# A change to a kernel

A Trainium2 kernel in raw Bass. Each change is traced through the code before it is run; then its result is given, and at the end why.

## The inputs

From the reference program:

~~~python
kernel_name = 'mk_gnn_preln_d2_gnn_r64_96c50f'
~~~

The reference program's inputs, by name, type and shape:

~~~text
x: float32 [50000, 128]
src: int32 [12500]
dst: int32 [12500]
edge_attr_128: float32 [12500, 128]
edge_weight1: float32 [12500, 1]
L0_gnn_W_in: float32 [128, 128]
L0_gnn_b_in: float32 [128]
L0_gnn_Wq: float32 [2, 128, 128]
L0_gnn_bq: float32 [2, 128]
L0_gnn_Wk: float32 [2, 128, 128]
L0_gnn_bk: float32 [2, 128]
L0_gnn_Wv: float32 [2, 128, 128]
L0_gnn_bv: float32 [2, 128]
L0_gnn_We: float32 [2, 1, 128]
L0_gnn_Wskip: float32 [2, 128, 128]
L0_gnn_bskip: float32 [2, 128]
L0_gnn_Wbeta: float32 [2, 384, 1]
L0_gnn_bn_gamma: float32 [2, 128]
L0_gnn_bn_beta: float32 [2, 128]
L1_gnn_u: float32 [64, 128]
L1_gnn_W1a: float32 [256, 256]
L1_gnn_b1a: float32 [256]
L1_gnn_W1b: float32 [256, 128]
L1_gnn_b1b: float32 [128]
L1_gnn_W2a: float32 [384, 256]
L1_gnn_b2a: float32 [256]
L1_gnn_W2b: float32 [256, 128]
L1_gnn_b2b: float32 [128]
~~~

## The kernel

This version passes the check below. Parts that the changes do not touch are left out, as marked.

~~~python
from collections import namedtuple
from contextlib import ExitStack, contextmanager
import concourse.bass as bass
from concourse import mybir
ALU = mybir.AluOpType
ACT = mybir.ActivationFunctionType
F32 = mybir.dt.float32
I32 = mybir.dt.int32
NODES, EDGES, D, HEADS, LAYERS = 50000, 12500, 128, 4, 2
HD = D // HEADS
TILE, TILES = 125, 4
CH = TILE * TILES
# ... lines 13 to 22 left out
def made(k):
    return k + AHEAD + 1
# ... lines 25 to 46 left out
def phase(nc, name, also=()):
# ... lines 48 to 56 left out
    with ExitStack() as ctx:
        yield Group(
            sb=lambda n, s, d=F32: ctx.enter_context(nc.sbuf_tensor(f"{name}_{n}", s, d)),
            ps=lambda n, s=(128, 512): ctx.enter_context(nc.psum_tensor(f"{name}_{n}", list(s), F32)),
# ... lines 61 to 68 left out
def hold(sp, seen, sem, value):
    sp.wait_ge(sem, value)
# ... lines 71 to 88 left out
def by_tile(ps):
    return ps[:, 0:CH].rearrange("f (j p) -> f j p", j=TILES)
def in_order(t, ordered):
    return t.rearrange("f (p j) -> f j p", j=TILES) if ordered else t.rearrange("f (j p) -> f j p", j=TILES)
def prepare(nc, a, w, scratch, early):
    with phase(nc, "prep") as ph, nc.Block() as block:
# ... lines 95 to 108 left out
        ps = ph.ps("small")
        psg = ph.ps("gate")
        n_loads = []
        @block.sync
        def _(sp):
# ... lines 114 to 117 left out
            for l in range(LAYERS):
                load(w.Wskip[:, l], a["L0_gnn_Wskip"][l])
            load(w2u[:], a["L1_gnn_W2a"][256:384])
            for l in range(LAYERS):
                load(w.Wq[:, l], a["L0_gnn_Wq"][l])
                load(w.Wk[:, l], a["L0_gnn_Wk"][l])
                load(w.Wv[:, l], a["L0_gnn_Wv"][l])
# ... lines 125 to 136 left out
        def _(act):
# ... lines 138 to 142 left out
            with nc.allow_non_contiguous_dma(reason="one word a partition"):
# ... lines 144 to 147 left out
                load(w.bskip[:], a["L0_gnn_bskip"].rearrange("l f -> f l"))
# ... lines 149 to 153 left out
                for name, t in (("bq", w.bq), ("bk", w.bk), ("bv", w.bv),
# ... lines 155 to 157 left out
                load(w.b1a[:], a["L1_gnn_b1a"].rearrange("(h f) -> f h", h=2))
                load(w.b1b[:], a["L1_gnn_b1b"].rearrange("(f o) -> f o", o=1))
            load(w.We[:], a["L0_gnn_We"].rearrange("l o f -> o l f"))
# ... lines 161 to 163 left out
        def _(pool):
            pool.memset(win[:], -1).then_inc(pool_made, 1)
            pool.memset(ones[:], 1.0).then_inc(ones_made, 1)
            pool.memset(w.ident[:], 0.0).then_inc(ones_made, 1)
            pool.memset(w.heads[:], 0.0).then_inc(ones_made, 1)
            pool.memset(w.blocks[:], 0.0).then_inc(ones_made, 1)
# ... lines 170 to 173 left out
            pool.affine_select(out=w.ident[:], in_=w.ident[:], compare_op=ALU.not_equal, fill=1.0, base=0,
# ... lines 175 to 177 left out
        def _(dve):
            n = 0
            def after(ins):
                nonlocal n
                n += 1
                ins.then_inc(dve_made, 1)
                dve.wait_ge(dve_made, n)
            dve.wait_ge(dst_loaded, 48)
            dve.tensor_tensor(cont[:], win[:, 1:CH + 2], win[:, 0:CH + 1], ALU.is_equal).then_inc(flags_made, 1)
            dve.wait_ge(loaded, all_loaded)
            dve.wait_ge(ones_made, 8)
            for h in range(HEADS):
                dve.memset(w.heads[h * HD:(h + 1) * HD, h * HD + 31:h * HD + 32], float(HD) ** -0.5)
                dve.memset(w.blocks[h * HD:(h + 1) * HD, h * HD:(h + 1) * HD], 1.0)
            for l in range(LAYERS):
                after(dve.tensor_tensor(gate_cols[:, l, 0:1], beta3[:, l, 0:1], beta3[:, l, 2:3], ALU.add))
                after(dve.tensor_tensor(gate_cols[:, l, 1:2], beta3[:, l, 1:2], beta3[:, l, 2:3], ALU.subtract))
                after(dve.tensor_scalar(w.gate_out[:, l], ones[:], gate_cols[:, l, 0:1], None, ALU.mult))
                after(dve.tensor_scalar(gate_x[:, l], ones[:], gate_cols[:, l, 1:2], None, ALU.mult))
            dve.wait_ge(pe_made, 1)
            after(dve.tensor_copy(wskipT[:].rearrange("p l f -> p (l f)"), ps[:, 0:LAYERS * D]))
# ... lines 199 to 205 stand in the diff
            after(dve.tensor_scalar(endi[:], lifted[:], float(NOWHERE), None, ALU.add))
            dve.sem_inc(dve_made, 99 - n)
        @block.tensor
        def _(pe):
            pe.wait_ge(loaded, all_loaded)
            pe.wait_ge(ones_made, 8)
            for l in range(LAYERS):
                last = pe.transpose(ps[:, l * D:(l + 1) * D], w.Wskip[:, l], w.ident[:])
            last.then_inc(pe_made, 1)
            pe.wait_ge(dve_made, 4 * LAYERS + 1)
            for l in range(LAYERS):
                pe.matmul(psg[:, l * D:(l + 1) * D], wskipT[:, l], gate_x[:, l], start=True, stop=True)
                pe.matmul(psg[:, LAYERS * D + l:LAYERS * D + l + 1], gate_x[:, l], w.bskip[:, l:l + 1], start=True, stop=True)
            for h in range(2):
                last = pe.matmul(psg[:, 300 + h:301 + h], w2u[:, h * 128:(h + 1) * 128], ucol[:], start=True, stop=True)
            last.then_inc(pe_made, 1)
def norm_stats(dve, x, st, stats_made):
    for j in range(x.shape[1]):
# ... lines 224 to 236 left out
def norm_relu(act, xn, x, rstd, nb, sem):
    for j in range(x.shape[1]):
        last = act.activation(xn[:, j], x[:, j], ACT.Relu, bias=nb[:, j:j + 1], scale=rstd[:, j:j + 1])
    last.then_inc(sem, 1)
def to_T(pe, ps, rows, ident, sem):
    for j in range(TILES):
        last = pe.transpose(ps[:, j * TILE:(j + 1) * TILE], rows[:, j], ident[0:TILE, 0:TILE])
    last.then_inc(sem, 1)
def to_rows(pe, ps, t, ident, ordered, sem):
    for j in range(TILES):
        last = pe.transpose(ps[0:TILE, j * D:(j + 1) * D], tile_cols(t, j, ordered), ident[:])
    last.then_inc(sem, 1)
def first_layer_in(nc, a, w, scratch, early, edge):
    U, X, DST, SRC, HALF = 6, 18, 4, 5, TILES // 2
    chunks = NCHUNK + 2 * ECHUNK
    rounds = chunks // U
    with phase(nc, "first", (early.written, early.flagged)) as ph:
# ... lines 254 to 260 left out
        h0, sig = ph.sb("h0", [128, 2, CH]), ph.sb("sig", [128, 2, CH])
        h1, y = ph.sb("h1", [128, DST, CH]), ph.sb("y", [128, SRC, CH])
        cont, ywn = ph.sb("cont", [128, 2, CH]), ph.sb("ywn", [128, CH])
        psT, psW, psX, psZ = ([ph.ps(f"{n}{s}") for s in range(2)] for n in ("psT", "psW", "psX", "psZ"))
# ... lines 265 to 268 left out
        names = "stats rstd nb xn xn2 xT h0 w_in h1 xz sig y ystats ywn"
# ... lines 270 to 275 left out
        def h1_of(k):
            q, r = k % U, k // U
            return h1[:, q] if q < DST else (edge.hd if q == DST else edge.hs)[:, r]
# ... lines 279 to 281 left out
        with nc.Block() as block:
            @block.sync
            def _(sp):
# ... lines 285 to 290 left out
                def load_index(k):
# ... lines 292 to 320 left out
                steps(chunks, [(-6, load_index), (0, load), (3, store_x), (11, load_flags), (17, store_h), (20, store_y)])
# ... lines 322 to 328 left out
            def _(pool):
# ... lines 330 to 344 left out
                steps(chunks, [(0, fetch)])
            @block.vector
            def _(dve):
                n = 0
                def after(ins):
                    nonlocal n
                    n += 1
                    ins.then_inc(root_step, 1)
                    dve.wait_ge(root_step, n)
# ... lines 354 to 382 left out
                def make_xn(k):
                    q, s = k % U, k // U % 2
                    dve.wait_ge(m.nb, made(k // U))
                    dve.wait_ge(m.xT, made(k - 2))
# ... lines 387 to 390 left out
                def make_y(k):
# ... lines 392 to 394 left out
                    dve.wait_ge(m.sig, kept(k))
                    dve.wait_ge(m.ystats, kept(k, U))
                    dve.wait_ge(y_stored[q], 16 * (k // U) + 16)
                    dve.scalar_tensor_tensor(out=y[:, q], in0=psX[k % 2][:, 0:CH], scalar=w.bskip[:, 0:1],
                                             in1=sig[:, k % 2], op0=ALU.add, op1=ALU.mult).then_inc(m.y, 1)
                def ystats(k):
# ... lines 401 to 403 left out
                    if q < DST:
                        dve.wait_ge(m.y, kept(k))
                        i = 4 * r + q
                        dve.bn_stats(w.ystats[:, i * 6:i * 6 + 6], y[:, q]).then_inc(m.ystats, 1)
# ... lines 408 to 410 left out
                    dve.wait_ge(m.ystats, kept(k, 1))
                    dve.scalar_tensor_tensor(out=ywn[:], in0=cont[:, r % 2], scalar=-1.0, in1=y[:, q], op0=ALU.add, op1=ALU.mult).then_inc(m.ywn, 1)
                    dve.wait_ge(m.ywn, made(r))
                    dve.bn_stats(w.wends[:, r * 6:r * 6 + 6], ywn[:]).then_inc(m.ystats, 1)
                steps(chunks, [(12, make_xn), (2, stats), (19, make_y), (20, ystats), (3, guess_root), (4, newton(0)), (5, newton(1)), (6, newton(2))])
            @block.tensor
            def _(pe):
                def turn(k):
# ... lines 419 to 421 left out
                    to_T(pe, psT[k % 2], xn[:, k % 2], w.ident, m.xT)
# ... lines 423 to 426 left out
                def skip(k):
# ... lines 428 to 433 left out
                    pe.matmul(psX[k % 2][:, 0:CH], w.Wskip[:, 0], h1_of(k), start=True, stop=True).then_inc(m.xz, 1)
                steps(chunks, [(13, turn), (15, first), (17, skip)])
            @block.scalar
            def _(act):
                def make_xn(k):
                    act.wait_ge(m.nb, made(k // U))
                    act.wait_ge(m.xT, made(k - 2))
                    q, s = k % U, k // U % 2
                    for j in range(HALF, TILES):
                        i = q * TILES + j
                        last = act.activation(xn[:, k % 2, j], x[:, k % X, j], ACT.Identity, bias=nb[:, s, i:i + 1], scale=rstd[:, s, i:i + 1])
                    last.then_inc(m.xn, 1)
                def make_h0(k):
                    act.wait_ge(m.xT, made(k))
# ... lines 448 to 452 left out
                def make_h1(k):
                    q = k % U
                    act.wait_ge(m.w_in, made(k))
                    if q < DST:
                        act.wait_ge(m.xz, kept(k, U))
# ... lines 458 to 460 left out
                    act.activation(h1_of(k), psW[k % 2][:, 0:CH], ACT.Relu, bias=w.b_in[:, 0:1]).then_inc(m.h1, 1)
                def make_sig(k):
                    if k % U == SRC:
                        return
                    act.wait_ge(m.xz, kept(k))
                    act.wait_ge(m.y, kept(k, 2))
                    act.activation(sig[:, k % 2], psZ[k % 2][:, 0:CH], ACT.Sigmoid, bias=w.gate_b[:, 0:1]).then_inc(m.sig, 1)
                steps(chunks, [(14, make_h0), (16, make_h1), (12, make_xn), (18, make_sig)])
def batch_norm_params(nc, w, l):
    with phase(nc, f"bn{l}") as ph, nc.Block() as block:
# ... lines 471 to 477 left out
        def _(dve):
            n = 0
            def after(ins):
                nonlocal n
                n += 1
                ins.then_inc(done, 1)
                dve.wait_ge(done, n)
            after(dve.bn_aggr(agg[:, 0], w.ystats[:]))
# ... lines 486 to 489 left out
            after(dve.tensor_tensor(tmp[:, 0:1], agg[:, 1, 0:1], agg[:, 2, 0:1], ALU.subtract))
            after(dve.scalar_tensor_tensor(out=tmp[:, 1:2], in0=tmp[:, 0:1], scalar=ratio, in1=agg[:, 0, 0:1], op0=ALU.mult, op1=ALU.add))
            after(dve.tensor_tensor(tmp[:, 2:3], sq[:, 2:3], sq[:, 1:2], ALU.subtract))
            after(dve.scalar_tensor_tensor(out=tmp[:, 3:4], in0=tmp[:, 2:3], scalar=ratio, in1=sq[:, 0:1], op0=ALU.mult, op1=ALU.add))
            after(dve.tensor_tensor(tmp[:, 4:5], tmp[:, 1:2], tmp[:, 1:2], ALU.mult))
            after(dve.tensor_tensor(tmp[:, 5:6], tmp[:, 3:4], tmp[:, 4:5], ALU.subtract))
# ... lines 496 to 500 left out
            after(dve.tensor_tensor(w.bn[:, 1:2], w.beta[:, l:l + 1], tmp[:, 6:7], ALU.subtract))
# ... lines 502 to 505 left out
def dense_second(nc, a, w, scratch, edge):
    U = 8
    with phase(nc, "second") as ph:
# ... lines 509 to 513 left out
        psR, psE, psXe, psZe = ph.ps("psR"), ph.ps("psE"), ph.ps("psXe"), ph.ps("psZe")
        psX = [ph.ps(f"psX{s}") for s in range(2)]
        psZ = [ph.ps(f"psZ{s}") for s in range(2)]
# ... lines 517 to 522 left out
        m = Group(**{n: ph.stage(n + "_made") for n in "si row bn h2 turned rows xz sig y ystats".split()})
        eyw, econt, eyb = (ph.sb(n, [128, 2, CH]) for n in ("eyw", "econt", "eyb"))
        eact = ph.sb("eact", [128, CH])
        hd, yd = edge.hd, edge.hs
        erows = ph.sb("erows", [TILE, 2, TILES, D])
        e_loaded, erows_stored = ph.loaded("e_loaded", 2), ph.stored("erows_stored", 2)
        e = Group(**{n: ph.stage(f"edge_{n}_made") for n in "yb bn bnw hn hw turned rows xz sig yw2 ywn ywstats init".split()})
# ... lines 530 to 536 left out
        with nc.Block() as block:
# ... lines 538 to 570 left out
            def _(act):
                def bn(k, q, r):
                    act.wait_ge(y_loaded[q // 2], 16 * r + 16)
                    act.activation(yin[:, q], yin[:, q], ACT.Relu, bias=w.bn[:, 1:2], scale=w.bn[:, 0:1]).then_inc(m.bn, 1)
# ... lines 575 to 579 left out
                def make_sig(k, q, r):
                    act.wait_ge(m.xz, made(k))
                    act.wait_ge(m.ystats, made(k - 8))
                    act.wait_ge(y_stored[k // 2 % 4], 16 * (k // 8) + 16)
                    act.activation(y[:, k % 8], psZ[q % 2][:, 0:CH], ACT.Sigmoid, bias=w.gate_b[:, 1:2]).then_inc(m.sig, 1)
                def edges_bn(c, s, r):
# ... lines 586 to 588 left out
                    act.activation(eact[:], eyb[:, s], ACT.Relu, bias=w.bn[:, 1:2], scale=w.bn[:, 0:1]).then_inc(e.bn, 1)
                    act.activation(eyw[:, s], eyw[:, s], ACT.Relu, bias=w.bn[:, 1:2], scale=w.bn[:, 0:1]).then_inc(e.bnw, 1)
                def edges_sig(c, s, r):
                    act.wait_ge(e.turned, made(c))
                    act.wait_ge(erows_stored[s], 32 * r + 16)
                    act.copy(flat(erows, s), psE[0:TILE]).then_inc(e.rows, 1)
                    act.wait_ge(e.xz, made(c))
                    act.activation(eyw[:, s], psZe[:, 0:CH], ACT.Sigmoid, bias=w.gate_b[:, 1:2]).then_inc(e.sig, 1)
# ... lines 597 to 607 left out
            def _(dve):
# ... lines 609 to 614 left out
                def make_h2(k, q, r):
                    dve.wait_ge(m.bn, made(k))
                    dve.wait_ge(h_loaded[q // 2], 16 * r + 16)
                    dve.wait_ge(m.xz, made(k - 4))
                    dve.wait_ge(m.turned, made(k - 4))
                    dve.tensor_tensor(h2[:, q % 4], yin[:, q], hin[:, q], ALU.add).then_inc(m.h2, 1)
                def make_y(k, q, r):
                    dve.wait_ge(m.sig, made(k))
                    dve.scalar_tensor_tensor(out=y[:, k % 8], in0=psX[q % 2][:, 0:CH], scalar=w.bskip[:, 1:2],
                                             in1=y[:, k % 8], op0=ALU.add, op1=ALU.mult).then_inc(m.y, 1)
                def ystats(k, q, r):
                    dve.wait_ge(m.y, made(k))
                    dve.bn_stats(w.ystats[:, k * 6:k * 6 + 6], y[:, k % 8]).then_inc(m.ystats, 1)
                def spread(c, s, r):
                    dve.wait_ge(e_loaded[s], 32 * r + 32)
                    dve.wait_ge(e.yb, made(c - 1))
                    dve.wait_ge(e.bn, made(c - 2))
                    dve.tensor_tensor_scan(eyb[:, s, ::-1], econt[:, s, ::-1], yd[:, at(c), ::-1], eyb[:, 1 - s, 0:1],
                                           ALU.mult, ALU.subtract).then_inc(e.yb, 1)
                def edges_h(c, s, r):
                    dve.wait_ge(e.bnw, made(c))
                    dve.tensor_tensor(eyw[:, s], eyw[:, s], hd[:, at(c)], ALU.add).then_inc(e.hw, 1)
                    dve.wait_ge(e.bn, made(c))
                    dve.wait_ge(e.hw, made(c))
                    dve.tensor_tensor(hd[:, at(c)], eact[:], hd[:, at(c)], ALU.add).then_inc(e.hn, 1)
                def edges_y(c, s, r):
                    dve.wait_ge(e.sig, made(c))
                    dve.scalar_tensor_tensor(out=eyw[:, s], in0=psXe[:, 0:CH], scalar=w.bskip[:, 1:2],
# ... lines 643 to 650 left out
                unrolled(NCHUNK, U, [(0, take_index), (3, take_row), (1, make_h2), (4, make_y), (5, ystats),
                                          (2, edges(spread)), (4, edges(edges_h)), (7, edges(edges_y))])
            @block.tensor
            def _(pe):
                def turn(k, q, r):
                    pe.wait_ge(m.rows, made(k - 1))
                    to_rows(pe, psR, h2[:, q % 4], w.ident, False, m.turned)
                def skip(k, q, r):
# ... lines 659 to 661 left out
                    pe.matmul(psX[q % 2][:, 0:CH], w.Wskip[:, 1], h2[:, q % 4], start=True, stop=True).then_inc(m.xz, 1)
                def turn_edges(c, s, r):
                    pe.wait_ge(e.hn, made(c))
                    pe.wait_ge(e.rows, made(c - 1))
                    to_rows(pe, psE, hd[:, at(c)], w.ident, True, e.turned)
# ... lines 667 to 669 left out
                    pe.matmul(psXe[:, 0:CH], w.Wskip[:, 1], eyw[:, s], start=True, stop=True).then_inc(e.xz, 1)
                unrolled(NCHUNK, U, [(2, skip), (2, turn), (5, edges(turn_edges))])
def dense_last(nc, a, w, scratch, out):
    U = 8
    with phase(nc, "last") as ph:
# ... lines 675 to 688 left out
        psR = [ph.ps(f"psR{s}") for s in range(2)]
        psT, psE = ph.ps("psT"), ph.ps("psE")
        psH = [ph.ps(f"psH{h}") for h in range(2)]
        psO = [ph.ps(f"psO{s}") for s in range(2)]
# ... lines 693 to 695 left out
        names = "bn xh turned x1 x1b stats sd rstd nb xn xT g hidden hid0 hid1 o_ps o"
# ... lines 697 to 707 left out
        with nc.Block() as block:
# ... lines 709 to 742 left out
            def _(act):
                def bn(k, q, r):
                    act.wait_ge(y_loaded[q // 2], 16 * r + 16)
                    act.wait_ge(m.turned, made(k - 2))
                    act.activation(act1[:, q % 2], yin[:, q], ACT.Relu, bias=w.bn[:, 1:2], scale=w.bn[:, 0:1]).then_inc(m.bn, 1)
                def deviation(k, q, r):
                    act.wait_ge(m.stats, made(k))
                    act.wait_ge(m.rstd, made(k - 4))
                    act.activation(sd[:, q % 4], st[:, q % 4, :, 2], ACT.Sqrt, bias=w.eps[0:TILE, 0:1], scale=1.0 / D).then_inc(m.sd, 1)
                def make_xn(k, q, r):
                    act.wait_ge(m.nb, made(k))
                    act.wait_ge(m.xT, made(k - 2))
                    norm_relu(act, xn[:, q % 2], x1[:, q], rstd[:, q % 4], nb[:, q % 4], m.xn)
                def make_g(k, q, r):
                    act.wait_ge(m.xT, made(k))
                    act.wait_ge(m.hidden, made(k - 2))
                    act.activation(g[:, q % 2], psT[:, 0:CH], ACT.Identity).then_inc(m.g, 1)
                def make_hid0(k, q, r):
                    act.wait_ge(m.hidden, made(k))
                    act.wait_ge(m.o_ps, made(k - 4))
                    act.activation(hid[:, q % 4, 0], psH[0][:, 0:CH], ACT.Relu, bias=w.b2u[:, 0:1]).then_inc(m.hid0, 1)
                def edges_bn(c, s, r):
                    act.wait_ge(e_loaded[s], 64 * r + 64)
                    act.wait_ge(e.h3, made(c - 2))
                    act.activation(eact[:, s], eyn[:, s], ACT.Relu, bias=w.bn[:, 1:2], scale=w.bn_neg[:]).then_inc(e.bn, 1)
# ... lines 768 to 780 left out
            def _(dve):
# ... lines 782 to 792 left out
                def bias(k, q, r):
# ... lines 794 to 813 left out
                def edges_rows(c, s, r):
                    dve.wait_ge(e.turned, made(c))
                    dve.wait_ge(e_stored[s], 32 * r + 16)
                    dve.tensor_tensor(flat(erows, s), psE[0:TILE], flat(exd, s), ALU.add).then_inc(e.rows, 1)
                unrolled(NCHUNK, U, [(4, edges(edges_h3)), (6, edges(edges_rows)), (9, make_hid1), (4, bias), (2, make_x1), (11, make_o), (2, stats)])
            @block.tensor
            def _(pe):
                def turn(k, q, r):
                    pe.wait_ge(m.bn, made(k))
                    pe.wait_ge(m.x1, made(k - 2))
                    to_rows(pe, psR[q % 2], act1[:, q % 2], w.ident, False, m.turned)
                def turn_back(k, q, r):
                    pe.wait_ge(m.xn, made(k))
                    pe.wait_ge(m.g, made(k - 1))
                    to_T(pe, psT, xn[:, q % 2], w.ident, m.xT)
# ... lines 829 to 844 left out
                def turn_edges(c, s, r):
                    pe.wait_ge(e.h3, made(c))
                    pe.wait_ge(e.rows, made(c - 1))
                    to_rows(pe, psE, eh3[:, s], w.ident, True, e.turned)
                unrolled(NCHUNK, U, [(5, edges(turn_edges)), (1, turn), (8, hidden), (6, turn_back), (10, output)])
# ... lines 850 to 861 left out
                                bounds_check=table.shape[0] - 1, oob_is_err=False).then_inc(sem, 16)
def scatter_ends(pool, seen, table, rows, index, sem):
    pool.sem_inc(seen, 1)
    for j in range(TILES):
        pool.indirect_dma_start(table, bass.IndirectOffsetOnAxis(index[:, j:j + 1], 0), rows[:, j], None,
                                bounds_check=table.shape[0] - 1, oob_is_err=False).then_inc(sem, 16)
def steps(n, stages):
    for t in range(min(0, min(lag for lag, _ in stages)), n + max(lag for lag, _ in stages)):
        for lag, stage in stages:
            if 0 <= t - lag < n:
                stage(t - lag)
def weight_row(a, k):
    return a["edge_weight1"][k * CH:(k + 1) * CH, :].rearrange("e o -> o e")
def compact_flags(scratch):
    t = scratch.ct[0:1, 0:CH + 1]
    return bass.AP(t.tensor, t.offset, [[CH, ECHUNK], [1, CH + 1]])
def run_row(table, col0):
    return table[0:1, bass.ds(col0, CH)].to_broadcast([128, CH])
def cont_window(scratch, col0):
# ... lines 881 to 886 stand in the diff
        qs, prod = ph.sb("qs", [128, 2, CH]), ph.sb("prod", [128, 2, CH])
        sel = ph.sb("sel", [128, C, 128])
        ind = ph.sb("ind", [128, 32])
        cont = ph.sb("cont", [128, CH + 1])
        apart = ph.sb("apart", [128, CH + 1])
        hflag, tflag, hmask, tmask = (ph.sb(n, [128, CH]) for n in ("hflag", "tflag", "hmask", "tmask"))
        fwd, bwd, run, ex, wt = (ph.sb(n, [128, CH]) for n in ("fwd", "bwd", "run", "ex", "wt"))
        tr, near, through, near_mask, through_mask, zmax, zsum = (
            ph.sb(n, [128, 2, 32]) for n in ("tr", "near", "through", "near_mask", "through_mask", "zmax", "zsum"))
        run_cont = ph.sb("run_cont", [128, U, CH + 1])
        vs, pv = qs, prod
        ewb = run_cont[:, :, 0:CH]
        o, sig, dx = (ph.sb(n, [128, 2, CH]) for n in ("o", "sig", "dx"))
        yd = edge.hs
# ... lines 901 to 907 stand in the diff
        idx = ph.sb("idx", [TILE, C, TILES], I32)
        idx_loaded, moved = ph.loaded("idx_loaded", U), ph.loaded("moved", U)
        if l == 0:
            er = ph.sb("er", [TILE, C, TILES, MAPW], I32)
# ... lines 912 to 918 stand in the diff
        LAST = C - 1
        with nc.Block() as block:
            @block.sync
            def _(sp):
                ph.start(sp)
                sp.wait_ge(made_first, 1)
                for h in range(HEADS):
                    sp.dma_start(cont[32 * h:32 * h + C], compact_flags(scratch)).then_inc(win_loaded, 16)
                def load_index(k):
                    q = k % U
                    if k >= U:
                        hold(sp, ph.seen, idx_loaded[q], 16 * (k // U))
                    sp.dma_start(idx[:, k], index_slot(scratch.src_row if l else scratch.end_index, k * CH)).then_inc(idx_loaded[q], 16)
                def store_hd(k):
                    sp.dma_start(cols_of(scratch.hdT, k * CH), hd[:, k]).then_inc(hd_stored, 16)
                def load_weights_wide(k):
                    q = k % U
                    hold(sp, ph.seen, m.kj, made(k - U))
                    sp.dma_start(ewb[:, q], weight_row(a, k).to_broadcast([128, CH])).then_inc(ewb_loaded[q], 16)
                def load_weight(k):
                    q = k % U
                    hold(sp, ph.seen, m.v, made(k - U))
                    sp.dma_start(ew[:, q], weight_row(a, k)).then_inc(ew_loaded[q], 16)
                def load_cont(k):
                    q = k % U
                    hold(sp, ph.seen, m.yn, made(k - U))
# ... lines 945 to 958 stand in the diff
                    sp.wait_ge(hd_stored, 16 * C)
                    sp.wait_ge(yd_stored, 16 * C)
            @block.tensor
            def _(pe):
                def turn(k):
                    pe.wait_ge(moved[k % U], 16 * TILES * (k // U + 1))
                    pe.wait_ge(m.hs, made(k - 1))
                    to_T(pe, psT, rows[:, k % U], w.ident, m.xT)
                def query_key(k):
                    s = k % 2
                    if l == 1:
                        pe.wait_ge(m.hs, made(k))
                    pe.wait_ge(m.qs, made(k - 2))
                    pe.wait_ge(m.kj, made(k - 2))
                    pe.matmul(psQ[s][:, 0:CH], w.Wq[:, l], hd[:, k], start=True, stop=True)
                    pe.matmul(psK[s][:, 0:CH], w.Wk[:, l], hs[:, k], start=True, stop=True).then_inc(m.qk, 1)
                def score(k):
# ... lines 976 to 1002 stand in the diff
                if l == 0:
                    pool.iota(er[:], [[CH, C], [1, TILES], [0, MAPW]], base=NODES, channel_multiplier=TILES).then_inc(made_first, 1)
                    pool.wait_ge(made_first, 2)
                def fetch(k):
                    q = k % U
                    pool.wait_ge(idx_loaded[q], 16 * (k // U) + 16)
                    pool.wait_ge(m.xT, made(k - U))
                    gather(pool, ph.seen, rows[:, q], scratch.h2, idx[:, k], moved[q])
                def scatter(k):
                    q = k % U
                    pool.wait_ge(idx_loaded[q], 16 * (k // U) + 16)
                    scatter_ends(pool, ph.seen, scratch.node_map, er[:, k], idx[:, k], moved[q])
                steps(C, [(0, fetch if l else scatter)])
            @block.scalar
            def _(act):
                def source(k):
                    act.wait_ge(m.xT, made(k))
                    act.activation(by_edge(hs[:, k]), by_tile(psT), ACT.Identity).then_inc(m.hs, 1)
                def query(k):
                    act.wait_ge(m.qk, made(k))
                    act.wait_ge(m.prod, made(k - 2))
# ... lines 1024 to 1039 stand in the diff
                def after(ins):
                    nonlocal n
                    n += 1
                    ins.then_inc(compact, 1)
                    dve.wait_ge(compact, n)
                def product(k):
                    s = k % 2
                    dve.wait_ge(ewb_loaded[k % U], 16 * (k // U + 1))
                    dve.wait_ge(m.qk, made(k))
                    dve.scalar_tensor_tensor(out=kj[:, s], in0=ewb[:, k % U], scalar=w.We_col[:, l:l + 1], in1=psK[s][:, 0:CH],
                                             op0=ALU.mult, op1=ALU.add).then_inc(m.kj, 1)
                    dve.wait_ge(m.kj, made(k))
                    dve.wait_ge(m.qs, made(k))
                    dve.wait_ge(m.score, made(k - 2))
                    dve.scalar_tensor_tensor(out=prod[:, s], in0=kj[:, s], scalar=w.bk[:, l:l + 1], in1=qs[:, s],
                                             op0=ALU.add, op1=ALU.mult).then_inc(m.prod, 1)
                def across(values, z, keep, op):
                    after(dve.transpose(tr[:, 0], values[:, 0:32]))
                    after(dve.transpose(tr[:, 1], values[:, CH - 32:CH]))
# ... lines 1059 to 1065 left out
                def prepare(k):
# ... lines 1067 to 1093 left out
                    elif k == 9:
                        after(dve.tensor_tensor(ind[:], w.ident[:, 0:32], w.ident[:, 32:64], ALU.add))
                        after(dve.tensor_tensor(ind[:], ind[:], w.ident[:, 64:96], ALU.add))
                        after(dve.tensor_tensor(ind[:], ind[:], w.ident[:, 96:128], ALU.add))
                    elif 10 <= k < 15:
                        c = 5 * (k - 10)
                        after(dve.tensor_tensor(sel[:, c:c + 5], w.blocks[:].rearrange("p (o m) -> p o m", o=1).to_broadcast([128, 5, 128]),
# ... lines 1101 to 1112 left out
                steps(C, [(0, product), (0, prepare)] + [(0, count)] * l)
                score = psS[:, 0:CH]
                dve.wait_ge(m.score, made(LAST))
                if l == 1:
                    dve.wait_ge(rcnt_stored, 16)
                after(dve.tensor_tensor_scan(fwd[:], apart[:, 0:CH], score, -BIG, ALU.add, ALU.max))
                after(dve.tensor_tensor_scan(bwd[:, ::-1], apart[:, CH:0:-1], psS[:, CH - 1::-1], -BIG, ALU.add, ALU.max))
                after(dve.tensor_tensor(run[:], fwd[:], bwd[:], ALU.max))
                before, behind = across(run, zmax, through_mask, ALU.max)
                after(dve.scalar_tensor_tensor(out=run[:], in0=hmask[:], scalar=before, in1=run[:], op0=ALU.add, op1=ALU.max))
                after(dve.scalar_tensor_tensor(out=run[:], in0=tmask[:], scalar=behind, in1=run[:], op0=ALU.add, op1=ALU.max))
                dve.tensor_tensor(run[:], score, run[:], ALU.subtract).then_inc(shifted, 1)
                dve.wait_ge(exps_made, 1)
                after(dve.tensor_tensor_scan(fwd[:], cont[:, 0:CH], ex[:], 0.0, ALU.mult, ALU.add))
                after(dve.tensor_tensor_scan(bwd[:, ::-1], cont[:, CH:0:-1], ex[:, ::-1], 0.0, ALU.mult, ALU.add))
                after(dve.tensor_tensor(fwd[:], fwd[:], ex[:], ALU.subtract))
                after(dve.tensor_tensor(run[:], fwd[:], bwd[:], ALU.add))
                before, behind = across(run, zsum, through, ALU.add)
                after(dve.scalar_tensor_tensor(out=run[:], in0=hflag[:], scalar=before, in1=run[:], op0=ALU.mult, op1=ALU.add))
                after(dve.scalar_tensor_tensor(out=run[:], in0=tflag[:], scalar=behind, in1=run[:], op0=ALU.mult, op1=ALU.add))
                after(dve.reciprocal(bwd[:], run[:]))
                dve.tensor_tensor(wt[:], ex[:], bwd[:], ALU.mult).then_inc(m.weight, 1)
                def weigh(k):
# ... lines 1136 to 1145 stand in the diff
                    dve.tensor_tensor_scan(o[:, s], run_cont[:, q, 0:CH], pv[:, s], o[:, 1 - s, CH - 1:CH] if k else 0.0,
# ... lines 1147 to 1159 stand in the diff
                    dve.scalar_tensor_tensor(out=yd[:, k], in0=run_cont[:, q, 1:CH + 1], scalar=-1.0, in1=dx[:, s], op0=ALU.add, op1=ALU.mult).then_inc(m.yn, 1)
                    dve.wait_ge(m.yn, made(k))
                    dve.bn_stats(w.ends[:, k * 6:k * 6 + 6], yd[:, k]).then_inc(m.ystats, 1)
                steps(C, [(0, weigh), (0, total), (1, combine)])
def edge_last(nc, a, w, scratch, out):
    U = 4
    N2 = 2 * TILES
    with phase(nc, "elast") as ph:
        si, ends = (ph.sb(n, [TILE, U, TILES], I32) for n in ("si", "ends"))
        x = ph.sb("x", [TILE, U, N2, D])
        xb = ph.sb("xb", [TILE, U, TILES, D])
        ea = ph.sb("ea", [TILE, U, TILES, D])
        xn = ph.sb("xn", [TILE, 2, N2, D])
        st = ph.sb("st", [TILE, U, N2, 3])
        sd = ph.sb("sd", [TILE, U, N2])
        rstd, nb = ph.sb("rstd", [TILE, U, N2]), ph.sb("nb", [TILE, U, N2])
        g = ph.sb("g", [128, U, 2, CH])
        eT = ph.sb("eT", [128, 2, CH])
        cont, rcnt = ph.sb("cont", [128, U, CH]), ph.sb("rcnt", [128, U, CH])
# ... lines 1179 to 1182 left out
        psT = [ph.ps(f"psT{s}") for s in range(2)]
        psH = [ph.ps(f"psH{s}") for s in range(2)]
        psG = [ph.ps(f"psG{s}") for s in range(2)]
        psM, psO = ph.ps("psM"), ph.ps("psO")
# ... lines 1187 to 1189 left out
        names = ("xb stats sd rstd nb xn xT g eaT eT hid0 hid1 hidden psm msg tot mean "
# ... lines 1191 to 1193 left out
        with nc.Block() as block:
# ... lines 1195 to 1229 left out
            def _(dve):
# ... lines 1231 to 1237 left out
                def bias(k, q, r):
# ... lines 1239 to 1244 left out
                def half(k, q, r):
                    dve.wait_ge(m.hidden, made(k))
                    dve.wait_ge(m.psm, made(k - 2))
                    dve.tensor_scalar(hid[:, q % 2, 1], psH[1][:, 0:CH], w.b1a[:, 1:2], 0.0, ALU.add, ALU.max).then_inc(m.hid1, 1)
# ... lines 1249 to 1271 left out
                unrolled(ECHUNK, U, [(2, bias), (0, stats), (6, output), (3, add_bias), (4, total), (5, half2), (3, half)])
            @block.tensor
            def _(pe):
                def turn(k, q, r):
                    pe.wait_ge(m.xn, made(k))
                    pe.wait_ge(m.eT, made(k - 1))
                    for j in range(TILES):
                        for s in range(2):
                            last = pe.transpose(psT[s][:, j * TILE:(j + 1) * TILE], xn[:, q % 2, s * TILES + j], w.ident[0:TILE, 0:TILE])
                    last.then_inc(m.xT, 1)
# ... lines 1282 to 1296 left out
                def turn_attr(k, q, r):
                    pe.wait_ge(ea_loaded[q], 32 * r + 32)
                    pe.wait_ge(m.g, made(k))
                    for j in range(TILES):
                        last = pe.transpose(psT[0][:, j * TILE:(j + 1) * TILE], ea[:, q, j], w.ident[0:TILE, 0:TILE])
# ... lines 1302 to 1318 left out
                unrolled(ECHUNK, U, [(3, turn), (6, output), (4, message), (3, turn_attr), (5, hidden2), (3, hidden)])
            @block.scalar
            def _(act):
                def deviation(k, q, r):
                    act.wait_ge(m.stats, made(k))
                    act.wait_ge(m.rstd, made(k - U))
                    act.activation(sd[:, q], st[:, q, :, 2], ACT.Sqrt, bias=w.eps[0:TILE, 0:1], scale=1.0 / D).then_inc(m.sd, 1)
                def make_xn(k, q, r):
                    act.wait_ge(m.nb, made(k))
                    act.wait_ge(m.xT, made(k - 2))
                    norm_relu(act, xn[:, q % 2], x[:, q], rstd[:, q], nb[:, q], m.xn)
                def make_g(k, q, r):
                    act.wait_ge(m.xT, made(k))
                    act.wait_ge(m.hidden2, made(k - U))
                    act.activation(g[:, q, 0], psT[0][:, 0:CH], ACT.Identity)
                    act.activation(g[:, q, 1], psT[1][:, 0:CH], ACT.Identity).then_inc(m.g, 1)
                def make_msg(k, q, r):
                    act.wait_ge(m.psm, made(k))
                    act.wait_ge(m.tot, made(k - 2))
                    act.activation(by_edge(msg[:, q % 2]), by_tile(psM), ACT.Identity, bias=w.b1b[:, 0:1]).then_inc(m.msg, 1)
                def make_eT(k, q, r):
                    act.wait_ge(m.eaT, made(k))
                    act.wait_ge(m.hidden, made(k - 2))
                    act.activation(eT[:, q % 2], psT[0][:, 0:CH], ACT.Identity).then_inc(m.eT, 1)
                def half(k, q, r):
                    act.wait_ge(m.hidden, made(k))
                    act.wait_ge(m.psm, made(k - 2))
                    act.activation(hid[:, q % 2, 0], psH[0][:, 0:CH], ACT.Relu, bias=w.b1a[:, 0:1]).then_inc(m.hid0, 1)
                def half2(k, q, r):
                    act.wait_ge(m.hidden2, made(k))
                    act.wait_ge(m.o_ps, made(k - 2))
                    act.activation(hid2[:, q % 2, 0], psG[0][:, 0:CH], ACT.Relu, bias=w.b2u[:, 0:1]).then_inc(m.hid20, 1)
                unrolled(ECHUNK, U, [(3, make_g), (2, make_xn), (4, make_msg), (3, make_eT), (5, half2), (3, half), (1, deviation)])
def program(nc, a, out):
    dram = lambda n, s, d=F32: nc.dram_tensor(n, s, d, kind="Internal").ap()
    scratch = Group(
        ct=dram("ct", (1, EDGES + 1)), rcnt=dram("rcnt", (1, EDGES)), end_index=dram("end_index", (EDGES,), I32),
        node_map=dram("node_map", (NODES, MAPW), I32),
        src_row=dram("src_row", (EDGES,), I32),
        hT=dram("hT", (128, NODES)), yT=dram("yT", (128, NODES)),
        h2=dram("h2_rows", (NODES + EDGES, D)), x1=dram("x1_rows", (NODES + EDGES, D)),
        xd=dram("xd_rows", (EDGES, D)), x1d=dram("x1d_rows", (EDGES, D)),
        hdT=dram("hdT", (128, EDGES)), ydT=dram("ydT", (128, EDGES)),
        ywT=dram("ywT", (128, EDGES)))
    with ExitStack() as ctx:
        sb = lambda n, s, d=F32: ctx.enter_context(nc.sbuf_tensor(n, s, d))
        L = LAYERS
# ... lines 1366 to 1376 stand in the diff
            bn=sb("bn", [128, 2]), bn_neg=sb("bn_neg", [128, 1]))
        with ExitStack() as resident:
            kept = lambda n, s, d=F32: resident.enter_context(nc.sbuf_tensor(n, s, d))
            edge = Group(hd=kept("hd", [128, ECHUNK, CH]), hs=kept("hs", [128, ECHUNK, CH]))
            map_words = edge.hd[0:TILE, MAP0:ECHUNK].rearrange("p c e -> p (c e)")[:, 0:NODES // TILE * MAPW].bitcast(I32)
            with ExitStack() as opening:
                opened = lambda n, s, d: opening.enter_context(nc.sbuf_tensor(n, s, d))
                early = Group(cont=opened("flags", [ECHUNK, CH + 1], F32), endi=opened("endi", [ECHUNK, CH], I32),
                              ident_map=map_words.rearrange("p (n w) -> p n w", w=MAPW),
                              written=nc.alloc_semaphore("maps_written"), flagged=nc.alloc_semaphore("flags_written"))
                prepare(nc, a, w, scratch, early)
                first_layer_in(nc, a, w, scratch, early, edge)
            attention(nc, a, w, scratch, 0, edge)
            batch_norm_params(nc, w, 0)
            dense_second(nc, a, w, scratch, edge)
            attention(nc, a, w, scratch, 1, edge)
        batch_norm_params(nc, w, 1)
        dense_last(nc, a, w, scratch, out)
        edge_last(nc, a, w, scratch, out)
# ... lines 1396 to 1413 left out
~~~

## The check

Each version is built for the chip and then run in the instruction-level simulator with its race detector on. The run must end, and the outputs must be finite and agree with the reference within bounds. A version can fail by a data race, a semaphore race, a deadlock, NaN or inf, wrong values, a read of memory that it has not written, or a refusal by the build. The simulator fills memory that was never written with NaN and refuses most reads of bytes that still belong to an earlier tile.

## Change 1, to the kernel above

~~~diff
--- before.py
+++ after.py
@@ -199,7 +199,7 @@
             dve.wait_ge(pe_made, 2)
             after(dve.tensor_copy(w.gate_h[:].rearrange("p l f -> p (l f)"), psg[:, 0:LAYERS * D]))
             after(dve.tensor_copy(w.gate_b[:], psg[:, LAYERS * D:LAYERS * D + LAYERS]))
-            after(dve.tensor_scalar(w.gate_bh[:], w.gate_b[:], 0.5, None, ALU.mult))
+            after(dve.tensor_scalar(w.minus[:], w.ident[:], -1.0, None, ALU.mult))
             after(dve.tensor_tensor(w.b2u[:], psg[:, 300:302], b2a[:], ALU.add))
             after(dve.tensor_tensor(apart[:], win[:, 1:CH + 1], win[:, 2:CH + 2], ALU.not_equal))
             after(dve.scalar_tensor_tensor(out=lifted[:], in0=win[:, 1:CH + 1], scalar=float(-NOWHERE), in1=apart[:], op0=ALU.add, op1=ALU.mult))
@@ -881,6 +881,7 @@
     return scratch.ct[0:1, col0:col0 + CH + 1].to_broadcast([128, CH + 1])
 def attention(nc, a, w, scratch, l, edge):
     U, C = 4, ECHUNK
+    EARLY = C if l else 10
     with phase(nc, f"att{l}") as ph:
         hd, hs = edge.hd, edge.hs
         ew = ph.sb("ew", [1, U, CH])
@@ -901,7 +902,7 @@
         kj = dx
         bank = [ph.ps(f"bank{i}") for i in range(8)]
         psQ, psK, psS, psT = bank[0:2], bank[2:4], bank[4], bank[5]
-        psV, psB = bank[0:2], bank[2:4]
+        psV, psB, psE = bank[0:2], bank[2:4], bank[6:8]
         psX, psZ = [bank[4], bank[6]], [bank[5], bank[7]]
         ew_loaded, ewb_loaded, cont_loaded = (ph.loaded(n, U) for n in ("ew_loaded", "ewb_loaded", "cont_loaded"))
         win_loaded, made_first = ph.count("win_loaded"), ph.count("made_first")
@@ -912,7 +913,7 @@
         else:
             rows = ph.sb("rows", [TILE, U, TILES, D])
         hd_stored, yd_stored = ph.count("hd_stored"), ph.count("yd_stored")
-        names = "xT hs qk qs kj prod score weight spread v vs pv o xz gated sig dx gx y yn ystats"
+        names = "xT hs qk qs kj prod score weight spread v vs pv o xz gated xo sig dx gx y yn ystats"
         m = Group(**{n: ph.stage(n + "_made") for n in names.split()})
         compact, shifted, exps_made = (ph.count(n) for n in ("compact_step", "shifted", "exps_made"))
         counted, rcnt_stored = ph.count("counted"), ph.count("rcnt_stored")
@@ -945,14 +946,25 @@
                     if k < U:
                         hold(sp, ph.seen, m.kj, made(LAST))
                     sp.dma_start(run_cont[:, q], cont_window(scratch, k * CH)).then_inc(cont_loaded[q], 16)
+                def late_weight(k):
+                    if k >= EARLY:
+                        load_weight(k)
+                def late_cont(k):
+                    if k >= U:
+                        load_cont(k)
                 def store_yd(k):
                     hold(sp, ph.seen, m.yn, made(k))
                     sp.dma_start(cols_of(scratch.ydT, k * CH), yd[:, k]).then_inc(yd_stored, 16)
-                steps(C, [(0, load_index), (0, load_weights_wide)] + [(0, store_hd)] * l)
+                steps(C, [(0, load_index), (0, load_weights_wide)] + [(0, store_hd), (0, load_weight)] * l)
+                if l == 0:
+                    steps(U, [(0, load_weight)])
+                    steps(U, [(0, load_cont)])
+                    for k in range(U, EARLY):
+                        load_weight(k)
                 if l == 1:
                     sp.wait_ge(counted, 1)
                     sp.dma_start(scratch.rcnt.rearrange("o (c e) -> (o c) e", e=CH), bwd[0:C]).then_inc(rcnt_stored, 16)
-                steps(C, [(0, load_weight), (0, load_cont)] + [(4, store_yd)] * l)
+                steps(C, [(0, load_cont), (4, store_yd)] if l else [(0, late_weight), (0, late_cont)])
                 for q in range(U):
                     sp.wait_ge(moved[q], 16 * TILES * len(range(q, C, U)))
                 if l == 1:
@@ -976,27 +988,39 @@
                     pe.wait_ge(m.prod, made(k))
                     pe.matmul(psS[:, 0:CH], w.heads[:, 31 - k:159 - k], prod[:, k % 2], start=(k == 0), stop=(k == LAST)).then_inc(m.score, 1)
                 def value(k):
+                    if EARLY <= k < EARLY + 2:
+                        pe.wait_ge(m.qs, made(LAST))
+                    ps = (psE if k < EARLY else psV)[k % 2]
+                    pe.wait_ge(ew_loaded[k % U], 16 * (k // U + 1))
+                    pe.wait_ge(m.vs, made(k - 2))
+                    pe.matmul(ps[:, 0:CH], w.Wv[:, l], hs[:, k], start=True, stop=False)
+                    pe.matmul(ps[:, 0:CH], w.We[:, l], ew[:, k % U], start=False, stop=True).then_inc(m.v, 1)
+                def late_value(k):
+                    if k >= EARLY:
+                        value(k)
+                def spread(k):
                     if k < 2:
                         pe.wait_ge(m.kj, made(LAST))
-                        pe.wait_ge(m.qs, made(LAST))
-                    pe.wait_ge(ew_loaded[k % U], 16 * (k // U + 1))
-                    pe.wait_ge(m.vs, made(k - 2))
-                    pe.matmul(psV[k % 2][:, 0:CH], w.Wv[:, l], hs[:, k], start=True, stop=False)
-                    pe.matmul(psV[k % 2][:, 0:CH], w.We[:, l], ew[:, k % U], start=False, stop=True).then_inc(m.v, 1)
-                def spread(k):
                     pe.wait_ge(m.weight, made(0))
                     pe.wait_ge(m.pv, made(k - 2))
                     pe.matmul(psB[k % 2][:, 0:CH], sel[:, k], wt[:], start=True, stop=True).then_inc(m.spread, 1)
                 def skip(k):
-                    pe.wait_ge(m.dx, made(k - 2))
-                    pe.wait_ge(m.sig, made(k - 2))
-                    pe.matmul(psX[k % 2][:, 0:CH], w.Wskip[:, l], hd[:, k], start=True, stop=True)
+                    if k < 2:
+                        pe.wait_ge(m.vs, made(EARLY - 1))
+                    pe.wait_ge(m.gx, made(k - 2))
+                    pe.matmul(psX[k % 2][:, 0:CH], w.Wskip[:, l], hd[:, k], start=True, stop=k >= EARLY)
                     pe.matmul(psZ[k % 2][:, 0:CH], w.gate_h[:, l], hd[:, k], start=True, stop=False).then_inc(m.xz, 1)
                 def gate(k):
                     pe.wait_ge(m.o, made(k))
                     pe.matmul(psZ[k % 2][:, 0:CH], w.gate_out[:, l], o[:, k % 2], start=False, stop=True).then_inc(m.gated, 1)
-                steps(C, [(0, turn)] * l + [(l, query_key), (l + 1, score)])
-                steps(C, [(0, value), (0, spread), (1, skip), (1, gate)])
+                    if k < EARLY:
+                        pe.matmul(psX[k % 2][:, 0:CH], w.minus[:], o[:, k % 2], start=False, stop=True).then_inc(m.xo, 1)
+                if l == 1:
+                    steps(C, [(0, turn), (1, query_key), (2, score), (1, value)])
+                else:
+                    steps(C, [(0, query_key), (1, score)])
+                    steps(EARLY, [(0, value)])
+                steps(C, [(0, late_value), (0, spread), (1, skip), (1, gate)])
             @block.gpsimd
             def _(pool):
                 pool.memset(cont[:], 0.0).then_inc(made_first, 1)
@@ -1024,16 +1048,29 @@
                     act.activation(qs[:, k % 2], psQ[k % 2][:, 0:CH], ACT.Identity, bias=w.bq[:, l:l + 1]).then_inc(m.qs, 1)
                 def value(k):
                     act.wait_ge(m.v, made(k))
+                    act.activation(hs[:, k], psE[k % 2][:, 0:CH], ACT.Identity, bias=w.bv[:, l:l + 1]).then_inc(m.vs, 1)
+                def late_value(k):
+                    if k < EARLY:
+                        return
+                    act.wait_ge(m.v, made(k))
                     act.wait_ge(m.pv, made(k - 2))
                     act.activation(vs[:, k % 2], psV[k % 2][:, 0:CH], ACT.Identity, bias=w.bv[:, l:l + 1]).then_inc(m.vs, 1)
                 def gate(k):
                     act.wait_ge(m.gated, made(k))
                     act.wait_ge(m.gx, made(k - 2))
                     act.activation(sig[:, k % 2], psZ[k % 2][:, 0:CH], ACT.Sigmoid, bias=w.gate_b[:, l:l + 1]).then_inc(m.sig, 1)
-                steps(C, [(0, source)] * l + [(l, query)])
+                if l == 1:
+                    steps(C, [(0, source), (1, query), (1, value)])
+                else:
+                    steps(C, [(0, query)])
+                    for k in range(4):
+                        value(k)
                 act.wait_ge(shifted, 1)
                 act.activation(ex[:], run[:], ACT.Exp).then_inc(exps_made, 1)
-                steps(C, [(0, value), (1, gate)])
+                if l == 0:
+                    for k in range(4, EARLY):
+                        value(k)
+                steps(C, [(0, late_value), (1, gate)])
             @block.vector
             def _(dve):
                 n = 0
@@ -1136,10 +1173,12 @@
                     s = k % 2
                     dve.wait_ge(m.spread, made(k))
                     dve.wait_ge(m.vs, made(k))
-                    dve.tensor_tensor(pv[:, s], psB[s][:, 0:CH], vs[:, s], ALU.mult).then_inc(m.pv, 1)
+                    dve.tensor_tensor(pv[:, s], psB[s][:, 0:CH], hs[:, k] if k < EARLY else vs[:, s], ALU.mult).then_inc(m.pv, 1)
                 def total(k):
                     s, q = k % 2, k % U
                     dve.wait_ge(cont_loaded[q], 16 * (k // U + 1))
+                    if 0 <= k - 2 < EARLY:
+                        dve.wait_ge(m.xo, made(k - 2))
                     dve.wait_ge(m.gated, made(k - 2))
                     dve.wait_ge(m.pv, made(k))
                     dve.wait_ge(m.o, made(k - 1))
@@ -1147,13 +1186,19 @@
                                            ALU.mult, ALU.add).then_inc(m.o, 1)
                 def combine(k):
                     s, q = k % 2, k % U
-                    dve.wait_ge(m.xz, made(k))
-                    dve.wait_ge(m.o, made(k))
-                    dve.scalar_tensor_tensor(out=dx[:, s], in0=psX[s][:, 0:CH], scalar=w.bskip[:, l:l + 1], in1=o[:, s],
-                                             op0=ALU.add, op1=ALU.subtract).then_inc(m.dx, 1)
-                    dve.wait_ge(m.sig, made(k))
-                    dve.wait_ge(m.dx, made(k))
-                    dve.tensor_tensor(dx[:, s], sig[:, s], dx[:, s], ALU.mult).then_inc(m.gx, 1)
+                    if k < EARLY:
+                        dve.wait_ge(m.sig, made(k))
+                        dve.wait_ge(m.xo, made(k))
+                        dve.scalar_tensor_tensor(out=dx[:, s], in0=psX[s][:, 0:CH], scalar=w.bskip[:, l:l + 1], in1=sig[:, s],
+                                                 op0=ALU.add, op1=ALU.mult).then_inc(m.gx, 1)
+                    else:
+                        dve.wait_ge(m.xz, made(k))
+                        dve.wait_ge(m.o, made(k))
+                        dve.scalar_tensor_tensor(out=dx[:, s], in0=psX[s][:, 0:CH], scalar=w.bskip[:, l:l + 1], in1=o[:, s],
+                                                 op0=ALU.add, op1=ALU.subtract).then_inc(m.dx, 1)
+                        dve.wait_ge(m.sig, made(k))
+                        dve.wait_ge(m.dx, made(k - EARLY))
+                        dve.tensor_tensor(dx[:, s], sig[:, s], dx[:, s], ALU.mult).then_inc(m.gx, 1)
                     dve.wait_ge(m.gx, made(k))
                     dve.tensor_tensor(dx[:, s], dx[:, s], o[:, s], ALU.add).then_inc(m.y, 1)
                     dve.wait_ge(m.y, made(k))
@@ -1366,11 +1411,11 @@
         w = Group(
             W_in=sb("W_in", [128, D]), Wq=sb("Wq", [128, L, D]), Wk=sb("Wk", [128, L, D]), Wv=sb("Wv", [128, L, D]),
             Wskip=sb("Wskip", [128, L, D]), We=sb("We", [1, L, D]), We_col=sb("We_col", [128, L]), gate_h=sb("gate_h", [128, L, D]),
-            gate_out=sb("gate_out", [128, L, D]), heads=sb("heads", [128, D + 32]), blocks=sb("blocks", [128, D]), ident=sb("ident", [128, 128]),
+            gate_out=sb("gate_out", [128, L, D]), heads=sb("heads", [128, D + 32]), blocks=sb("blocks", [128, D]), ident=sb("ident", [128, 128]), minus=sb("minus", [128, 128]),
             W1a=sb("W1a", [128, 2, 256]), W1b=sb("W1b", [128, 2, D]), W2a=sb("W2a", [128, 2, 256]),
             W2b=sb("W2b", [128, 2, D]), b_in=sb("b_in", [128, 1]), bq=sb("bq", [128, L]), bk=sb("bk", [128, L]),
             bv=sb("bv", [128, L]), bskip=sb("bskip", [128, L]), gamma=sb("gamma", [128, L]), beta=sb("beta", [128, L]),
-            gate_b=sb("gate_b", [128, L]), gate_bh=sb("gate_bh", [128, L]), b1a=sb("b1a", [128, 2]),
+            gate_b=sb("gate_b", [128, L]), b1a=sb("b1a", [128, 2]),
             b1b=sb("b1b", [128, 1]), b2u=sb("b2u", [128, 2]), b2b=sb("b2b", [TILE, D]),
             power=sb("power", [128, 2 * TILES]), eps=sb("eps", [128, 2 * TILES]), two=sb("two", [128, 1]),
             ystats=sb("ystats", [128, 6 * NCHUNK]), ends=sb("ends", [128, 6 * ECHUNK]), wends=sb("wends", [128, 6 * ECHUNK]),
~~~

### Trace

1. Hunks in order.
 - prepare: the DVE write of `w.gate_bh` becomes `w.minus` = -`w.ident`.
 - `EARLY = C if l else 10`.
 - `psE = bank[6:8]`, sharing banks with psX[1] and psZ[1].
 - Stage `xo` is added.
 - SP: the order of weight and cont loads changes, touching ew and run_cont.
 - PE: `value` goes to psE or psV, `spread` takes the kj wait, `skip` changes waits and flags, `gate` gains a minus matmul into psX with xo for k < EARLY, and the loops are reordered.
 - ACT: early `value` writes `hs[:, k]`; late values write vs.
 - DVE: weigh, total and combine get early and late forms.
 - w: `minus` [128,128] is added and `gate_bh` is dropped.

2. `w.minus`: is ident complete when DVE reads it? DVE passes `dve.wait_ge(ones_made, 8)` earlier, the same count PE requires before transposing with `w.ident`. The operation is SBUF to SBUF and fp32, so legal. `after` is still called once here, so n and `99 - n` agree. Later blocks read minus after the prepare block ends. No printed line still reads `gate_bh`; the omitted lines cannot be checked.

3. Space: the tensors' own sizes grow by 512 - 8 = 504 bytes per partition, alignment aside. The total cannot be formed from the printed lines. The eight PSUM banks existed already.

4. Layer 1 PE and ACT, with EARLY = 25. PE trip t runs turn(t), query_key(t-1), score(t-2), value(t-1). ACT trip t runs source(t), query(t-1), value(t-1). Can ACT overwrite `hs[:, k]` while PE still reads it? ACT waits `m.v, made(k)`, attached to the second matmul of value(k). query_key(k) and both value matmuls precede or are that instruction, and the Trainium skill's TensorE page states that matmuls complete in program order. The overwrite is ordered. The earlier write by source(k) is ordered too, through m.hs, PE and m.v.

5. Does that loop stall? At t=6, turn(6) needs hs(5), made at ACT trip 5. query_key(5) needs qs(3) and kj(3). score(4) needs prod(4), which needs qs(4) from ACT trip 5. value(5) needs vs(3) from ACT trip 4 and ew slot 1. SP issues load_weight(5) after v(1). ACT value(5) in trip 6 needs PE value(5) in trip 6, and nothing in that PE trip needs ACT beyond trip 5. At t=25, query_key(24) and value(24) follow the same pattern. SP reaches load_index(6) after load_weight(5), which needs only v(1), so the gather feeding turn(6) is not held.

6. Layer 0 PE: after all scores, value(0..9) run in psE. ACT does values 0..3, then waits `shifted`. PE value(4) needs vs(2), value(5) needs vs(3), and value(6) needs vs(4), so PE stops there until exp is issued. Does DVE need PE for shifted? It needs `m.score, made(LAST)`, already issued. So shifted comes, ACT runs exp and values 4..9, and PE continues.

7. Layer 0 SP: weights 0..3, cont 0..3 (holding kj LAST), then weights 4..9 holding v(0)..v(5). v(5) exists without exp, as step 6 shows. Then late trips: k=4 cont(4) holds yn(0); k=9 holds yn(5); k=10 weight(10) holds v(6). PE late_value(10) needs weight(10), which stands behind cont(9) and yn(5). combine(5) runs in DVE trip 6, needing spread(6), sig(5) and xo(5), all from PE trip 6. No cycle. At k=24 the weight stands behind yn(19), made in DVE trip 20, again earlier. Each slot has one DMA in flight: weight(k) waits v(k-4), which followed that slot's previous full count.

8. PSUM reuse. psE[k%2] is rewritten after vs(k-2). psV first use at k=10 and 11 waits `m.qs, made(LAST)`; from 12 on, vs(k-2) covers it. psB at k<2 waits kj LAST, draining banks 2 and 3. skip at k<2 waits `m.vs, made(EARLY - 1)`: vs(9) or vs(24), so every ACT read of banks 6 and 7 is over. Bank 4 was last read by DVE for `run`, before weight(0), which spread(0) waited for. Bank 5 in layer 1 was last read by source(24), and PE waited for hs(24) in query_key(24).

9. `skip` replaces the dx and sig waits by gx(k-2). Early gx reads psX itself after waiting sig, so both banks are drained. Late gx follows the dx wait and the sig wait. For k=10, gx(8) is early; for k=12, gx(10) is late. Both count once per k.

10. Is the accumulation sound? For k<10, psX gets Wskip with `start=True, stop=False`, psZ is opened and closed in its own bank, then psX gets minus with `start=False, stop=True`. Spread and late_value for the next k use other banks, so no start clears this group. The flag `stop=k >= EARLY` closes it for k=10 and later. Result: x - o, as minus is symmetric.

11. DVE combine early: waits sig(k) and xo(k), then (psX + bskip) * sig equals the former product, and y adds o. It has one PSUM input. Late: the first dx increment happens at k=10 and the wait is `made(k - EARLY)` = made(0), one increment; at k=24 made(14), fifteen increments. In layer 1 this branch never runs and nobody waits on dx.

12. o reuse: total(k) rewrites `o[:, s]`, whose readers for chunk k-2 are the gate matmul (gated), the minus matmul (xo), DVE's own y (and dx in the late form), and total(k-1) for its carry, covered by the wait on `m.o, made(k - 1)`. The new guard `0 <= k - 2 < EARLY` covers k=2..11 in layer 0 and 2..24 in layer 1. At k=12, xo(10) does not exist and is not awaited. ACT sig(k) waits gx(k-2), the last reader of that sig slot in either form.

13. weigh reads `hs[:, k]` for early k, and yd is the same memory. combine(k) writes `yd[:, k]` one trip later, after total(k) waited `m.pv, made(k)`. Chunk k is touched by no other value. Late vs(10) writes qs slot 0 after pv(8); the old prod reads of qs are finished since score LAST precedes shifted. pv in prod is likewise written only after the last score.

14. Weighing. Every new access has a printed ordering, and each dependency points to an earlier trip. The riskiest is ACT writing values over `hs[:, k]`, closed by `act.wait_ge(m.v, made(k))` plus in-order matmuls; next is bank 6/7 reuse, closed by `pe.wait_ge(m.vs, made(EARLY - 1))`. What remains open is the unformed space total with about 500 extra bytes, and omitted lines. The forecast is a pass.

Verdict before the run: it passes the check (chance of passing: 87 in 100).

### Result

The version passed the check. It also gave the right result on a Trainium2 chip.

## Why change 1 passed

A near version deadlocked:

~~~text
DeadlockException: Deadlock detected!
simulate(): machine quiescent with 10 timeline(s) still parked — deadlock:
  Core 0: PE waits for SP, SP waits for DVE, DVE waits for PE.
  Core 0: PE is stuck at I-10126 (EventSemaphore, just before kernel.py:990): att0_ew_loaded1 (Sem104) is 16 and must be >= 32. SP I-9831 (DMACopy, kernel.py:942) would add 16, but comes 3 instructions after I-9827, where SP is stuck; 4 more instructions would add to it.
[cut]
~~~

From that version to this one:

~~~diff
--- before.py
+++ after.py
@@ -941,7 +941,4 @@
                     hold(sp, ph.seen, m.v, made(k - U))
                     sp.dma_start(ew[:, q], weight_row(a, k)).then_inc(ew_loaded[q], 16)
-                def load_weight_rest(k):
-                    if l == 0 and k >= U:
-                        load_weight(k)
                 def load_cont(k):
                     q = k % U
@@ -950,4 +947,10 @@
                         hold(sp, ph.seen, m.kj, made(LAST))
                     sp.dma_start(run_cont[:, q], cont_window(scratch, k * CH)).then_inc(cont_loaded[q], 16)
+                def late_weight(k):
+                    if k >= EARLY:
+                        load_weight(k)
+                def late_cont(k):
+                    if k >= U:
+                        load_cont(k)
                 def store_yd(k):
                     hold(sp, ph.seen, m.yn, made(k))
@@ -956,8 +959,11 @@
                 if l == 0:
                     steps(U, [(0, load_weight)])
+                    steps(U, [(0, load_cont)])
+                    for k in range(U, EARLY):
+                        load_weight(k)
                 if l == 1:
                     sp.wait_ge(counted, 1)
                     sp.dma_start(scratch.rcnt.rearrange("o (c e) -> (o c) e", e=CH), bwd[0:C]).then_inc(rcnt_stored, 16)
-                steps(C, [(0, load_weight_rest), (0, load_cont)] + [(4, store_yd)] * l)
+                steps(C, [(0, load_cont), (4, store_yd)] if l else [(0, late_weight), (0, late_cont)])
                 for q in range(U):
                     sp.wait_ge(moved[q], 16 * TILES * len(range(q, C, U)))
~~~

The fragile place is layer 0's early values. PE issues `steps(EARLY, [(0, value)])` before any spread, skip or gate, so the weights for k = 4 to 9 must arrive before DVE has produced any yn. `load_cont(k)` for k >= U holds `m.yn, made(k - U)`.

In the near version SP ran `[(0, load_weight_rest), (0, load_cont)]`. In trip 4 it issued weight 4, then stopped at cont 4 on yn(0), likely the I-9827 of the message. Weight 5 stood behind it. PE sat at value(5): `att0_ew_loaded1` was 16 and had to be 32. yn(0) needs spread and gate from PE, so PE waited for SP, SP for DVE and DVE for PE, as printed.

This version issues `for k in range(U, EARLY): load_weight(k)` before any cont past 3. Weights 4 to 9 need only v(0) to v(5). value(4) and value(5) need vs(2) and vs(3), which ACT makes before `act.wait_ge(shifted, 1)`. The conts placed ahead hold only kj(LAST). From k = 10, `late_weight` stands behind cont k-1 and yn(k-5), which PE's earlier trips feed.

The rule, that a queue blocked at a wait issues nothing behind it, is shown by the message.

The trace in hindsight. The forecast was right. Step 7 decided it: "weights 4..9 holding v(0)..v(5)", with step 6 showing that v(5) exists without exp. That is the cycle the near version met at value(5).

Step 7 has one false piece: "spread(6), sig(5) and xo(5), all from PE trip 6". sig(5) is made by ACT, in its gate(5) of trip 6, after PE's gated(5); spread(6) and xo(5) do come from PE trip 6. No cycle follows. Step 14's "each dependency points to an earlier trip" is also false as worded: sig(5) in ACT trip 6 waits for gated(5) of PE trip 6, and combine(5) in DVE trip 6 waits for both engines' trip 6. Those waits stay within one trip and close no cycle.

The result settles the open space total with about 500 extra bytes. It also settles the left-out lines, on which step 2 rested for other uses of `gate_bh`.

To carry over. When matmuls move ahead of a loop and their input loads share a queue with loads that wait on that loop's results, check that every load the moved part needs is issued before the first such wait.
